# A change to a kernel

A Trainium2 kernel in raw Bass. Each change is traced through the code before it is run; then its result is given, and at the end why.

## The inputs

From the reference program:

~~~python
kernel_name = 'mk_decoder_postln_d2_seqx_r2_1117a1'
~~~

The reference program's inputs, by name, type and shape:

~~~text
x: float32 [8, 100, 512]
ctx_1024: float32 [8, 722, 512]
mask_BxS2_ik0: int32 [8, 722]
L0_attn_lmlg: float32 [512]
L0_attn_theta: float32 [512]
L0_attn_last_conv_init: float32 [512]
L0_xattn_Wq: float32 [512, 512]
L0_xattn_bq: float32 [512]
L0_xattn_Wk: float32 [512, 512]
L0_xattn_bk: float32 [512]
L0_xattn_Wv: float32 [512, 512]
L0_xattn_bv: float32 [512]
L0_xattn_Wo: float32 [512, 512]
L0_xattn_bo: float32 [512]
L0_ffn_U1: float32 [512, 128]
L0_ffn_V1: float32 [128, 2048]
L0_ffn_b1: float32 [2048]
L0_ffn_U2: float32 [2048, 128]
L0_ffn_V2: float32 [128, 512]
L0_ffn_b2: float32 [512]
L1_attn_Wq: float32 [512, 512]
L1_attn_Wk: float32 [512, 512]
L1_attn_Wv: float32 [512, 512]
L1_attn_Wo: float32 [512, 512]
L1_attn_gn_weight: float32 [512]
L1_attn_gn_bias: float32 [512]
L1_xattn_Wq: float32 [512, 512]
L1_xattn_Wkv: float32 [512, 1024]
L1_xattn_Wproj: float32 [512, 512]
L1_xattn_bproj: float32 [512]
L1_ffn_w1_w: float32 [2048, 512]
L1_ffn_w1_s: float32 [2048]
L1_ffn_w2_w: float32 [2048, 512]
L1_ffn_w2_s: float32 [2048]
L1_ffn_h1_w: float32 [2048, 2048]
L1_ffn_h1_s: float32 [2048]
L1_ffn_h2_w: float32 [2048, 2048]
L1_ffn_h2_s: float32 [2048]
L1_ffn_w3_w: float32 [512, 2048]
L1_ffn_w3_s: float32 [512]
~~~

## The kernel

This version passes the check below. Parts that the changes do not touch are left out, as marked.

~~~python
import concourse.bass as bass
from concourse import mybir
from contextlib import ExitStack
from collections import namedtuple
NB, T, D = 8, 100, 512
KEYS = 722
H, HD = 16, 32
P = 128
C = D // P
TOK = NB * T
HALF = TOK // 2
G = H // C
# ... lines 13 to 17 left out
KA = 512
HALVES = ((0, 362), (362, KEYS - 362))
PIECES = ((0, KA), (KA, KEYS - KA))
KC = 128
NKC = -(-KEYS // KC)
# ... lines 23 to 29 left out
for _n, _k in COLUMNS:
    COL_AT[_n] = sum(k for _, k in COLUMNS[:len(COL_AT)])
NCOL = sum(k for _, k in COLUMNS)
LN_CONV, LN_ATT0, LN_FFN0, LN_RET, LN_ATT1, LN_FFN1 = (NB * i for i in range(6))
BLOCKS = {}
_n = 0
for _name, _k in [("wk0", 2), ("wv0", 2), ("wq0", 2), ("wo0", 2), ("u1", 1), ("v1", 2), ("u2", 2), ("v2", 1),
                  ("rq", 2), ("rk", 2), ("rv", 2), ("ro", 2), ("wk1", 2), ("wv1", 2), ("wq1", 2), ("wo1", 2),
                  ("w12", M), ("h1", 2 * M), ("h2", 2 * M), ("w3", 2 * C)]:
    BLOCKS[_name] = _n
    _n += _k
Pair = namedtuple("Pair", "hi lo")
# ... lines 42 to 47 stand in the diff
R_UNITS = 4 * C
def key_rows(j):
    return min(KC, KEYS - j * KC)
def decoder_kernel(nc, d):
    fp32, f32r, i32 = mybir.dt.float32, mybir.dt.float32r, mybir.dt.int32
    ACT, ALU, AX = mybir.ActivationFunctionType, mybir.AluOpType, mybir.AxisListType
    top = [-(-nc.sbuf_base // 64) * 64]
    LIMIT = nc.sbuf_usable_end
    def at(name, shape, dt):
        n = 4
        for x in shape[1:]:
            n *= x
        t = nc.alloc_sbuf_tensor_at(name, shape, dt, offset=top[0])
        top[0] += -(-n // 32) * 32
        assert top[0] <= LIMIT, (name, top[0], LIMIT)
        return t
# ... lines 64 to 66 left out
    with ctx:
# ... lines 68 to 70 left out
        x_res = at("x_res", [T, NB, D], fp32)
        ident = at("ident", [P, P], fp32)
        cols = at("cols", [P, NCOL], fp32)
        y = at("y", [T, 2, D], fp32)
# ... lines 75 to 79 left out
        shared_end = top[0]
        xT = pair("xT", [P, C, TOK])
        resid = at("resid", [T, 2, D], fp32)
        rows = at("rows", [T, 3, D], fp32)
        sel = at("sel", [H, C, P], fp32)
        phase_at = top[0]
        wkv_at = top[0]
        wk, wv = pair("wk", [P, C, D]), pair("wv", [P, C, D])
        wqo_at = top[0]
        wqo = pair("wqo", [P, C, D])
        craw_at = top[0]
        ctx_raw = at("ctx_raw", [P, 2, KEYS], fp32)
        cT_at = top[0]
        cT = pair("cT", [P, C, KEYS])
        vv_at = top[0]
        vv = pair("vv", [P, NKC, D])
# ... lines 96 to 101 stand in the diff
        mask_raw = at("mask_raw", [T, KEYS], i32)
        rsum = at("rsum", [T, H], fp32)
        rinv = at("rinv", [T, P], fp32)
        nmax = at("nmax", [T, 2], fp32)
        pmax = at("pmax", [T, 2], fp32)
# ... lines 107 to 109 left out
        top[0] = shared_end
# ... lines 111 to 113 left out
        assert top[0] <= shared_end + 2 * 4 * C * TOK
        top[0] = conv_at
# ... lines 116 to 120 left out
        top[0] = shared_end
        acc = at("acc", [P, C, TOK], fp32)
        top[0] = wkv_at
        v1, u2 = pair("v1", [P, FF]), pair("u2", [P, M, RANK])
        assert top[0] <= wqo_at
        top[0] = cT_at
        u1, v2 = pair("u1", [P, C, RANK]), pair("v2", [P, D])
        f_p, f_q = pair("f_p", [P, TOK]), pair("f_q", [P, TOK])
        assert top[0] <= vv_at
        top[0] = vv_at
        f_act, f_g = at("f_act", [P, 4, HALF], fp32), pair("f_g", [P, 4, HALF])
        assert top[0] <= kT_at
        top[0] = wkv_at
        qk = [at("q_rope", [P, C, TOK], fp32), at("k_rope", [P, C, TOK], fp32)]
        kb, xb = pair("kb", [P, C, T]), pair("xb", [P, C, T])
        assert top[0] <= wqo_at
        top[0] = wqo_at
        rqo = pair("rqo", [P, C, D])
        assert top[0] <= craw_at
        ctab, stab = at("ctab", [P, T], fp32), at("stab", [P, T], fp32)
        rotm = at("rotm", [P, P], fp32)
        assert top[0] <= cT_at
        top[0] = cT_at
        qbd = pair("qbd", [P, C, G, T])
        vb = pair("vb", [T, D])
        r_o, r_oT = at("r_o", [P, C, T], fp32), pair("r_oT", [P, C, T])
        assert top[0] <= vv_at
        top[0] = vv_at
        decay = at("decay", [T, H, T], fp32)
        p_raw, pb = at("p_raw", [T, 2, G * T], fp32), pair("pb", [T, 2, G * T])
        gd, gsq = at("gd", [T, D], fp32), at("gsq", [T, D], fp32)
        gsum, gneg, gvar = (at(n, [T, H], fp32) for n in ("gsum", "gneg", "gvar"))
        gsum2, geps, groot = (at(n, [T, H], fp32) for n in ("gsum2", "geps", "groot"))
        assert top[0] <= kT_at
        top[0] = kT_at
        rk, rv = pair("rk", [P, C, D]), pair("rv", [P, C, D])
        cosx, sinx = at("cosx", [P, 2, HALF], fp32), at("sinx", [P, 2, HALF], fp32)
        top[0] = shared_end
# ... lines 159 to 164 left out
        psS = [ps("psS0", 2 * KA), ps("psS1", 2 * KA)]
        psT = ps("psT", 2 * KA)
        psO = ps("psO", KA)
        psJ = ps("psJ", KA)
        ln_bank = [psO[:, :], psJ[:, :]]
        bank4 = [t[:, i:i + KA] for i in (0, KA) for t in psS]
        tx_bank = bank4
        bank4b = [psT[:, 0:KA], psT[:, KA:2 * KA], psO[:, :], psJ[:, :]]
        consts_in, conv_in, x_in, small_ready = sem("consts_in"), sem("conv_in"), sem("x_in"), sem("small_ready")
        raw_in = [sem("raw_in0"), sem("raw_in1")]
        w_hi, w_split = sem("w_hi"), sem("w_split")
        dve_chain, act_chain = sem("dve_chain"), sem("act_chain")
        ln_in, ln_y, ln_stat, ln_mv = sem("ln_in"), sem("ln_y"), sem("ln_stat"), sem("ln_mv")
        ln_eps, ln_rstd, ln_x = sem("ln_eps"), sem("ln_rstd"), sem("ln_x")
        tx_mm, tx_hi, tx_lo = sem("tx_mm"), sem("tx_hi"), sem("tx_lo")
        conv_done = sem("conv_done")
        out_done = sem("out_done")
# ... lines 182 to 188 stand in the diff
        R = sems("ret_", "tables_in q_mm q_raw rot_mm cos sin rope zero kb_hi k_ready x_ready q_hi q_ready v_mm v_hi "
                         "v_lo s_mm decayed p_hi p_lo pv_mm g_sum g_mean g_dev g_sq g_sum2 g_eps g_root g_norm to_mm "
                         "o_affine o_hi o_lo")
        E = sems("ffn1_", "blk_used w_mm silu gated g_hi g_lo m_mm act conv_hi conv_lo")
        mx_raw, apart = sem("mx_raw"), sem("apart")
        def wait(eng, s, v):
            if isinstance(v, int) and v <= 0:
                return
            eng.wait_ge(s, v)
        def wait_apart(eng, s, v):
            wait(eng, s, v)
            if not isinstance(v, int):
                eng.sem_inc(apart, 1)
        def block_parts(name, i, w):
            n = BLOCKS[name] + i
            tall = w.hi.shape[1] if len(w.hi.shape) == 3 else 1
            wide = min(BLK, w.hi.shape[-1] * tall)
            src = raw[:, n % 2, 0:wide]
            if len(w.hi.shape) == 2:
                sl = slice(wide * i, wide * (i + 1))
                return w.hi[:, sl], w.lo[:, sl], src
            k = wide // w.hi.shape[-1]
            sl = slice(k * i, k * (i + 1))
            return w.hi[:, sl, :], w.lo[:, sl, :], src.rearrange("p (a b) -> p a b", a=k)
# ... lines 213 to 223 left out
        def _(sp):
            def blocks(name, k0, k):
                for i in range(k0, k0 + k):
                    n = BLOCKS[name] + i
                    wait(sp, w_split, n - 1)
                    sp.dma_start(raw[:, n % 2, :], d[name][i]).then_inc(raw_in[n % 2], 16)
            def context(a, b, cs):
                for c in cs:
# ... lines 232 to 237 stand in the diff
                    with nc.sync.Fori(1, NB) as b:
                        context(a, b, range(C))
                        sp.wait_ge(a.mask_done, b)
                        sp.dma_start(mask_raw[:, :], d["mask"][bass.ds(b, 1), :].broadcast_to([T, KEYS]))\
                          .then_inc(a.mask_in, 16)
                else:
                    with nc.sync.Fori(1, NB) as b:
                        context(a, b, range(C))
            sp.dma_start(cols[:, :], d["cols"]).then_inc(conv_in, 16)
            sp.dma_start(kvec[:, :, :], d["kvec"]).then_inc(conv_in, 16)
            blocks("wk0", 0, 2)
# ... lines 249 to 260 stand in the diff
            for n, k in (("u1", 1), ("v1", 2), ("u2", 2), ("v2", 1), ("rq", 2), ("rk", 2), ("rv", 2)):
                blocks(n, 0, k)
            sp.wait_ge(F.h_mm, 2 * M)
            sp.wait_ge(F.acc_mm, 2 * M)
            for t, n in ((ctab, "cos"), (stab, "sin"), (rotm, "rotm"), (decay, "decay")):
                sp.dma_start(t[:], d[n]).then_inc(R.tables_in, 16)
# ... lines 267 to 276 stand in the diff
                for e in range(2):
                    sp.wait_ge(w_split, 2 * i + (BLOCKS["w12"] + e - 1))
                    sp.dma_start(raw[:, e, :], d["ffn"][bass.ds(2 * i + e, 1)].rearrange("a p n -> (a p) n"))\
                      .then_inc(raw_in[e], 16)
            for b in range(NB):
                sp.wait_ge(ln_x, LN_LAST + b + 1)
                sp.dma_start(d["out"][b], x_res[:, b, :]).then_inc(out_done, 16)
            sp.wait_ge(out_done, 16 * NB)
        @block.gpsimd
        def _(pool):
            def split_lo(name, i, w):
                n = BLOCKS[name] + i
                hi, lo, src = block_parts(name, i, w)
                pool.wait_ge(w_hi, n + 1)
# ... lines 291 to 297 stand in the diff
                nc.gpsimd.tensor_tensor(qs.lo[:, :, :], q_all[:, :, bass.ds(b * T, T)], qs.hi[:, :, :], ALU.subtract)\
                  .then_inc(a.qs_done, 1)
            def mask_bias(a, b):
                wait_apart(pool, a.mask_in, 16 * (b + 1))
                wait_apart(pool, a.maxed, H * b)
                nc.gpsimd.tensor_scalar(maskb[:, :], mask_raw[:, :], 0.0, MASKED, ALU.is_equal, ALU.mult)\
                  .then_inc(a.mask_done, 1)
            def root(n, s):
                wait_apart(pool, ln_mv, n + 1)
                nc.gpsimd.tensor_scalar(veps[:, s, :], mv[:, s, 1:2], EPS, None, ALU.add).then_inc(ln_eps, 1)
                wait_apart(pool, ln_eps, n + 1)
                nc.gpsimd.tensor_tensor(rstd[:, s, :], veps[:, s, :], mhalf[0:T, 0:1], ALU.pow).then_inc(ln_rstd, 1)
            def add_bias(row, b, s, n, done):
                wait_apart(pool, ln_y, n - (0 if s is None else 1))
                s = s or 0
                nc.gpsimd.tensor_tensor(resid[:, s, :], x_res[:, b, :],
                                        rows[:, row, :], ALU.add).then_inc(done, 1)
            def attention(L, row, base):
                a = A[L]
                def batch(b, last, first=False):
                    if not first:
                        root(base + b - 1, 0)
                    if not last:
# ... lines 321 to 323 left out
                        if L == 1:
                            mask_bias(a, b + 1)
                    elif L == 0:
# ... lines 327 to 333 left out
                root(base + NB - 1, 0)
# ... lines 335 to 339 left out
            for i in range(2):
                split_lo("wv0", i, wv)
# ... lines 342 to 344 left out
            for b in range(NB):
                root(LN_CONV + b, b % 2)
            pool.wait_ge(conv_done, C * (NB + 1))
            nc.gpsimd.memset(p[:, :, KEYS:PK], 0.0).then_inc(A[0].pad_done, 1)
# ... lines 349 to 356 left out
            for b in range(NB):
                add_bias(1, b, b % 2, LN_FFN0 + b, ffn0_resid)
                root(LN_FFN0 + b, b % 2)
# ... lines 360 to 383 left out
            def keys_lo(b):
                wait_apart(pool, R.kb_hi, b + 1)
                nc.gpsimd.tensor_tensor(kb.lo[:, :, :], qk[1][:, :, bass.ds(b * T, T)], kb.hi[:, :, :], ALU.subtract)\
                  .then_inc(R.k_ready, 1)
            def retention_pool(b, front, back, norm2):
# ... lines 389 to 402 stand in the diff
            retention_pool(0, True, False, False)
            retention_pool(1, True, True, False)
            with nc.gpsimd.Fori(2, NB - 1) as b:
                retention_pool(b, True, True, True)
            retention_pool(NB - 1, True, True, True)
            retention_pool(NB, False, True, True)
            for i in range(2):
                split_lo("wk1", i, wk)
            retention_pool(NB + 1, False, False, True)
            for i in range(2):
                split_lo("wv1", i, wv)
            for i in range(2):
                split_lo("wq1", i, wqo)
            pool.wait_ge(ln_in, LN_RET + NB)
            mask_bias(A[1], 0)
            nc.gpsimd.memset(p[:, :, KEYS:PK], 0.0).then_inc(A[1].pad_done, 1)
# ... lines 419 to 423 left out
            def ffn_lo(i):
                for e in range(2):
                    wait_apart(pool, w_hi, 2 * i + (BLOCKS["w12"] + e + 1))
                    nc.gpsimd.tensor_tensor(fw.lo[:, e, :], raw[:, e, :], fw.hi[:, e, :], ALU.subtract)\
                      .then_inc(w_split, 1)
# ... lines 429 to 431 left out
            for b in range(NB):
                root(LN_FFN1 + b, b % 2)
        @block.scalar
        def _(act):
            def transposed_hi(n, b):
                act.wait_ge(tx_mm, n + 1)
                nc.scalar.activation(xT.hi[:, :, b * T:(b + 1) * T],
                                     tx_bank[n % 4][:, 0:C * T].rearrange("p (c t) -> p c t", c=C), ACT.Copy)\
                  .then_inc(tx_hi, 1)
            def weights_hi(name, i, w):
                n = BLOCKS[name] + i
                hi, _, src = block_parts(name, i, w)
# ... lines 444 to 453 stand in the diff
            def queries(a, bias):
                for i in range(2 * C):
                    m, h = i // 2, i % 2
                    act.wait_ge(a.q_mm, i + 1)
                    src = psS[i % 2][:, (i // 2 % 2) * KA:(i // 2 % 2) * KA + HALF]
                    dst = q_all[:, m, h * HALF:(h + 1) * HALF]
                    if bias:
                        nc.scalar.activation(dst, src, ACT.Identity, bias=att_bq[:, m:m + 1], scale=SCALE)\
                          .then_inc(a.q_done, 1)
                    else:
                        nc.scalar.activation(dst, src, ACT.Copy, scale=SCALE).then_inc(a.q_done, 1)
            def keys_hi(L, b, g, i):
                a = A[L]
                k0, kn = HALVES[i]
                act.wait_ge(a.k_mm, 8 * b + 2 * g + i + 1)
                dst = kT.hi[:, g % 2, k0:k0 + kn]
                if L == 0:
                    nc.scalar.activation(dst, psJ[:, 0:kn], ACT.Identity, bias=col("bk", g)).then_inc(a.k_hi, 1)
                else:
                    nc.scalar.activation(dst, psJ[:, 0:kn], ACT.Copy).then_inc(a.k_hi, 1)
            def values_hi(a, b, j):
                act.wait_ge(a.v_mm, NKC * b + j + 1)
# ... lines 476 to 478 left out
                nc.scalar.activation(vv.hi[0:n, j, :], psS[j % 2][0:n, 0:D], ACT.Copy).then_inc(a.v_hi, 1)
            def attention(L):
                a = A[L]
                def exps(b, h):
                    act.wait_ge(a.maxed, H * b + h + 1)
                    src = psS[h % 2][0:T, 0:KEYS] if L == 0 else p[:, h % 2, 0:KEYS]
                    nc.scalar.activation(p[:, h % 2, 0:KEYS], src, ACT.Exp, bias=nmax[:, h % 2:h % 2 + 1],
                                         accum_out=rsum[:, h:h + 1]).then_inc(a.exped, 1)
                def probs_hi(b, h):
# ... lines 488 to 491 left out
                    for i in range(2):
                        nc.scalar.activation(
                            pT.hi[:, pr % 2, HK * i:HK * i + HK, (h % 2) * T:(h % 2 + 1) * T],
                            psT[:, KA * i:KA * i + HK * T].rearrange("p (k t) -> p k t", k=HK), ACT.Copy)\
                          .then_inc(a.pt_hi, 1)
                def batch(b, last):
                    for t in range(H + 1):
# ... lines 499 to 503 left out
                        if i < 2 and g < C and t < 12:
                            keys_hi(L, b, g, i)
                        if t >= H - 1 and not last:
                            keys_hi(L, b + 1, 0, t - H + 1)
                        if 10 <= t < 10 + C and not last:
                            context_hi(a, b + 1, t - 10)
                        if L == 0 and last and 10 <= t < 10 + len(FFN0_BLOCKS):
                            if t == 10:
                                act.wait_ge(a.v_mm, NKC * NB)
                                act.wait_ge(a.k_mm, 2 * C * NB)
                            n, i = FFN0_BLOCKS[t - 10]
                            weights_hi(n, i, FFN0_W[n])
# ... lines 516 to 520 left out
                    nc.scalar.activation(rT[:, :], psT[0:H, 0:T], ACT.Copy).then_inc(a.rt_copied, 1)
# ... lines 522 to 524 left out
                    act.wait_ge(a.o_biased if L == 0 else a.o_scaled, b + 1)
                    nc.scalar.activation(oT.hi[:, :, :], oraw[:, :, :], ACT.Copy).then_inc(a.o_hi, 1)
# ... lines 527 to 529 left out
                if L == 0:
# ... lines 531 to 537 left out
            for i in range(2):
                weights_hi("wk0", i, wk)
# ... lines 540 to 546 left out
            for i in range(2):
                weights_hi("wv0", i, wv)
            for i in range(2):
                keys_hi(0, 0, 0, i)
            for i in range(2):
                weights_hi("wq0", i, wqo)
            for j in range(NKC):
                values_hi(A[0], 0, j)
            for b in range(NB):
                act.wait_ge(ln_in, LN_CONV + b + 1)
                wait(act, ln_x, LN_CONV + b - 1)
                nc.scalar.activation(y[:, b % 2, :], ln_bank[b % 2][0:T, :], ACT.Copy).then_inc(ln_y, 1)
# ... lines 559 to 561 left out
            nc.scalar.activation(att_bq[:, :], cols4("bq", C), ACT.Copy, scale=SCALE).then_inc(act_chain, 1)
            act.wait_ge(act_chain, 4)
            queries(A[0], True)
            act.wait_ge(A[0].q_done, 2 * C)
            queries_hi(A[0], 0)
            for i in range(2):
                weights_hi("wo0", i, wqo)
            attention(0)
            act.wait_ge(ln_in, LN_ATT0 + NB)
            for i in range(2):
                weights_hi("rq", i, rqo)
            for b in range(NB):
                transposed_hi(LN_ATT0 + b, b)
            for i in range(2):
                weights_hi("rk", i, rk)
            for h in range(2):
                act.wait_ge(F.p_mm, h + 1)
                nc.scalar.activation(f_p.hi[:, h * HALF:(h + 1) * HALF], bank4[2 * h][:, 0:HALF], ACT.Copy)\
                  .then_inc(F.p_hi, 1)
            for u in range(2 * M):
# ... lines 582 to 585 left out
                if u in (8, 16):
                    weights_hi("rv", u // 8 - 1, rv)
            for h in range(2):
                act.wait_ge(F.acc_mm, 2 * M - 1 + h)
                nc.scalar.activation(f_q.hi[:, h * HALF:(h + 1) * HALF], bank4[2 * h][:, 0:HALF], ACT.Copy)\
# ... lines 591 to 593 left out
            for u in range(R_UNITS):
                m, h = u // 2 % C, u % 2
                act.wait_ge(R.q_mm, u + 1)
                nc.scalar.activation(qk[u // (2 * C)][:, m, h * HALF:(h + 1) * HALF], bank4[u % 4][:, 0:HALF],
                                     ACT.Copy).then_inc(R.q_raw, 1)
            def operands_hi(b):
                ts = bass.ds(b * T, T)
                wait_apart(act, R.v_mm, b)
                nc.scalar.activation(xb.hi[:, :, :], xT.hi[:, :, ts], ACT.Copy)
                nc.scalar.activation(xb.lo[:, :, :], xT.lo[:, :, ts], ACT.Copy).then_inc(R.x_ready, 1)
                wait_apart(act, R.s_mm, C * b)
                for j in range(G):
                    r = slice(HD * j, HD * (j + 1))
                    last = nc.scalar.activation(qbd.hi[r, :, j, :], qk[0][r, :, ts], ACT.Copy)
                last.then_inc(R.q_hi, 1)
                nc.scalar.activation(kb.hi[:, :, :], qk[1][:, :, ts], ACT.Copy).then_inc(R.kb_hi, 1)
            def probs_hi(b, g):
                act.wait_ge(R.decayed, C * b + g + 1)
                wait(act, R.pv_mm, C * b + g - 1)
                nc.scalar.activation(pb.hi[:, g % 2, :], p_raw[:, g % 2, :], ACT.Copy).then_inc(R.p_hi, 1)
            def ffn_hi(i, e):
                act.wait_ge(raw_in[e], 16 * i + 16 * (BLOCKS["w12"] // 2 + 1))
                nc.scalar.activation(fw.hi[:, e, :], raw[:, e, :], ACT.Copy).then_inc(w_hi, 1)
            def retention_act(b, front, back):
                if front:
                    act.wait_ge(R.v_mm, b + 1)
                    wait(act, R.pv_mm, C * b)
                    nc.scalar.activation(vb.hi[:, :], psT[0:T, 0:D], ACT.Copy).then_inc(R.v_hi, 1)
                    for g in range(3):
                        probs_hi(b, g)
                    if not (isinstance(b, int) and b == NB - 1):
                        operands_hi(b + 1)
                    probs_hi(b, 3)
                if back:
                    act.wait_ge(R.to_mm, b)
                    wait(act, R.o_lo, b - 1)
                    for c in range(C):
                        last = nc.scalar.activation(r_o[:, c, :], psJ[:, c * T:(c + 1) * T], ACT.Identity,
                                                    bias=col("gnb", c), scale=col("gnw", c))
                    last.then_inc(R.o_affine, 1)
                    act.wait_ge(R.o_affine, b)
                    nc.scalar.activation(r_oT.hi[:, :, :], r_o[:, :, :], ACT.Copy).then_inc(R.o_hi, 1)
            act.wait_ge(R.rope, R_UNITS)
            act.wait_ge(R.zero, 2)
            operands_hi(0)
            for i in range(2):
                weights_hi("ro", i, rqo)
            retention_act(0, True, False)
# ... lines 642 to 659 stand in the diff
                values_hi(A[1], 0, j)
            queries(A[1], False)
            act.wait_ge(A[1].q_done, 2 * C)
            queries_hi(A[1], 0)
            for i in range(2):
                weights_hi("wo1", i, wqo)
# ... lines 666 to 682 left out
            for stage, (name, steps, func) in enumerate((("h1s", M, ACT.Gelu), ("h2s", M, ACT.Gelu),
                                                         ("w3s", C, ACT.Copy))):
                if stage:
                    act.wait_ge(E.m_mm, 2 * M * stage)
                    act.wait_ge(E.act, 2 * M * stage)
                    for k in range(M):
                        nc.scalar.activation(hid.hi[:, k, :], h_act[:, k, :], ACT.Copy).then_inc(E.conv_hi, 1)
# ... lines 690 to 710 left out
        def _(dve):
# ... lines 712 to 716 left out
            def norm_stats(n, s, src):
                nc.vector.bn_stats(stats[:, s, :], src).then_inc(ln_stat, 1)
                wait_apart(dve, ln_stat, n + 1)
                nc.vector.bn_aggr(mv[:, s, :], stats[:, s, :]).then_inc(ln_mv, 1)
            def norm_apply(n, s, src, b):
                dve.wait_ge(ln_rstd, n + 1)
                nc.vector.tensor_scalar(x_res[:, b, :], src,
                                        mv[:, s, 0:1], rstd[:, s, :], ALU.subtract, ALU.mult).then_inc(ln_x, 1)
            def transposed_lo(n, b):
                dve.wait_ge(tx_hi, n + 1)
                sl = slice(b * T, (b + 1) * T)
                nc.vector.tensor_tensor(xT.lo[:, :, sl],
                                        tx_bank[n % 4][:, 0:C * T].rearrange("p (c t) -> p c t", c=C),
                                        xT.hi[:, :, sl], ALU.subtract).then_inc(tx_lo, 1)
            def keys_lo(L, b, g, i):
                a = A[L]
                k0, kn = HALVES[i]
                dve.wait_ge(a.k_hi, 8 * b + 2 * g + i + 1)
                hi, lo = kT.hi[:, g % 2, k0:k0 + kn], kT.lo[:, g % 2, k0:k0 + kn]
                if L == 0:
                    nc.vector.scalar_tensor_tensor(lo, psJ[:, 0:kn], col("bk", g), hi, ALU.add, ALU.subtract)\
                      .then_inc(a.k_lo, 1)
                else:
                    nc.vector.tensor_tensor(lo, psJ[:, 0:kn], hi, ALU.subtract).then_inc(a.k_lo, 1)
            def values_lo(a, b, j):
                dve.wait_ge(a.v_hi, NKC * b + j + 1)
                n = key_rows(j)
                nc.vector.tensor_tensor(vv.lo[0:n, j, :], psS[j % 2][0:n, 0:D], vv.hi[0:n, j, :], ALU.subtract)\
                  .then_inc(a.v_lo, 1)
            def attention(L, base):
                a = A[L]
                def head_max(b, h):
                    wait_apart(dve, a.s_mm, H * b + h + 1)
                    m = nmax[:, h % 2:h % 2 + 1]
                    if L == 0:
                        nc.vector.tensor_reduce(m, psS[h % 2][0:T, 0:KEYS], AX.X, ALU.max, negate=True)\
                          .then_inc(a.maxed, 1)
                    else:
                        if h == 0:
                            wait_apart(dve, a.mask_done, b + 1)
                        nc.vector.tensor_tensor_reduce(out=p[:, h % 2, 0:KEYS], in0=psS[h % 2][0:T, 0:KEYS],
# ... lines 758 to 763 left out
                def probs_lo(b, h):
                    pr = h // 2
                    for i in range(2):
                        dve.wait_ge(a.pt_hi, 2 * (H * b + h) + i + 1)
                        sl = (slice(None), pr % 2, slice(HK * i, HK * i + HK), slice((h % 2) * T, (h % 2 + 1) * T))
                        nc.vector.tensor_tensor(pT.lo[sl],
                                                psT[:, KA * i:KA * i + HK * T].rearrange("p (k t) -> p k t", k=HK),
                                                pT.hi[sl], ALU.subtract).then_inc(a.pt_lo, 1)
# ... lines 772 to 780 left out
                def batch(b, last, first=False):
# ... lines 782 to 823 left out
                    dve.wait_ge(ln_in, base + b + 1)
# ... lines 825 to 833 left out
                norm_apply(base + NB - 1, 0, y[:, 0, :], NB - 1)
# ... lines 835 to 865 left out
            for k in range(1, NB):
# ... lines 867 to 870 left out
                if k in (4, 5):
                    keys_lo(0, 0, 0, k - 4)
# ... lines 873 to 880 left out
            for b in range(NB):
                dve.wait_ge(ln_y, LN_CONV + b + 1)
                norm_stats(LN_CONV + b, b % 2, y[:, b % 2, :])
                if b >= 1:
                    norm_apply(LN_CONV + b - 1, (b - 1) % 2, y[:, (b - 1) % 2, :], b - 1)
            norm_apply(LN_CONV + NB - 1, (NB - 1) % 2, y[:, (NB - 1) % 2, :], NB - 1)
# ... lines 887 to 891 left out
            def norm(n, b, s, src, other):
                dve.wait_ge(ln_in, n + 1)
                dve.wait_ge(ln_x, n - 1 if s is not None else n)
                s = s or 0
                nc.vector.tensor_tensor(y[:, s, :], src, other, ALU.add).then_inc(ln_y, 1)
                dve.wait_ge(ln_y, n + 1)
                norm_stats(n, s, y[:, s, :])
            def norms(base, bank, other, before, transposed=False):
                for b in range(NB):
                    before(b)
                    norm(base + b, b, b % 2, bank(b), other(b))
                    if b >= 1:
                        norm_apply(base + b - 1, (b - 1) % 2, y[:, (b - 1) % 2, :], b - 1)
                    if transposed and b >= 4:
                        transposed_lo(base + b - 4, b - 4)
                norm_apply(base + NB - 1, (NB - 1) % 2, y[:, (NB - 1) % 2, :], NB - 1)
# ... lines 908 to 910 left out
            for h in range(2):
                dve.wait_ge(F.p_hi, h + 1)
                sl = slice(h * HALF, (h + 1) * HALF)
                nc.vector.tensor_tensor(f_p.lo[:, sl], bank4[2 * h][:, 0:HALF], f_p.hi[:, sl], ALU.subtract)\
                  .then_inc(F.p_lo, 1)
            for u in range(2 * M):
# ... lines 917 to 920 left out
                nc.vector.tensor_tensor(f_g.lo[:, u % 4, :], f_act[:, u % 4, :], f_g.hi[:, u % 4, :], ALU.subtract)\
                  .then_inc(F.h_lo, 1)
            for h in range(2):
                dve.wait_ge(F.q_hi, h + 1)
                sl = slice(h * HALF, (h + 1) * HALF)
                nc.vector.tensor_tensor(f_q.lo[:, sl], bank4[2 * h][:, 0:HALF], f_q.hi[:, sl], ALU.subtract)\
# ... lines 927 to 937 left out
            def query_blocks_lo(b):
                ts = bass.ds(b * T, T)
                dve.wait_ge(R.q_hi, b + 1)
                for j in range(G):
                    r = slice(HD * j, HD * (j + 1))
                    last = nc.vector.tensor_tensor(qbd.lo[r, :, j, :], qk[0][r, :, ts], qbd.hi[r, :, j, :],
                                                   ALU.subtract)
# ... lines 945 to 950 stand in the diff
                    wait(dve, R.p_lo, C * b + g - 1)
                    nc.vector.tensor_tensor(p_raw[:, g % 2, :], bank4[g][0:T, 0:G * T],
                                            decay[:, G * g:G * (g + 1), :].rearrange("t h s -> t (h s)"), ALU.mult)\
                      .then_inc(R.decayed, 1)
                def p_lo(g):
                    dve.wait_ge(R.p_hi, C * b + g + 1)
                    nc.vector.tensor_tensor(pb.lo[:, g % 2, :], p_raw[:, g % 2, :], pb.hi[:, g % 2, :], ALU.subtract)\
                      .then_inc(R.p_lo, 1)
                if back:
                    dve.wait_ge(R.pv_mm, C * b)
                    nc.vector.tensor_reduce(gsum[:, :], heads(psO[0:T, 0:D]), AX.X, ALU.add).then_inc(R.g_sum, 1)
                    dve.wait_ge(R.g_sum, b)
                    nc.vector.tensor_scalar(gneg[:, :], gsum[:, :], -1.0 / HD, None, ALU.mult).then_inc(R.g_mean, 1)
# ... lines 964 to 980 stand in the diff
                if front:
                    decayed(2)
                    p_lo(1)
                if back:
# ... lines 985 to 990 stand in the diff
                    if not (isinstance(b, int) and b == NB - 1):
                        query_blocks_lo(b + 1)
                    p_lo(3)
                if back:
                    dve.wait_ge(R.o_hi, b)
                    nc.vector.tensor_tensor(r_oT.lo[:, :, :], r_o[:, :, :], r_oT.hi[:, :, :], ALU.subtract)\
                      .then_inc(R.o_lo, 1)
            query_blocks_lo(0)
            retention_dve(0, True, False, False)
            retention_dve(1, True, True, False)
            with nc.vector.Fori(2, NB - 1) as b:
# ... lines 1002 to 1013 stand in the diff
            for j in range(NKC):
                values_lo(A[1], 0, j)
            attention(1, LN_ATT1)
            for b in range(NB):
                transposed_lo(LN_ATT1 + b, b)
            def gate(i, q, first=False):
                dve.wait_ge(E.silu, 4 * i + q + 1)
# ... lines 1021 to 1025 left out
            def gate_parts(i, q):
# ... lines 1027 to 1030 left out
                nc.vector.tensor_tensor(hid.lo[sl], gated[:, q % 2, :], hid.hi[sl], ALU.subtract).then_inc(E.g_lo, 1)
# ... lines 1032 to 1038 left out
            for k in range(2 * M):
                dve.wait_ge(E.conv_hi, k + 1)
                nc.vector.tensor_tensor(hid.lo[:, k % M, :], h_act[:, k % M, :], hid.hi[:, k % M, :], ALU.subtract)\
                  .then_inc(E.conv_lo, 1)
            norms(LN_FFN1, lambda b: ln_bank[b % 2][0:T, :], lambda b: x_res[:, b, :], lambda b: None)
        @block.tensor
        def _(pe):
            def keys(a, b, g, i):
                k0, kn = HALVES[i]
                wait(pe, a.k_lo, 8 * b + 2 * g + i)
                for c in range(C):
                    sl = slice(P * g, P * (g + 1))
                    mm = three(psJ[:, 0:kn], (wk.hi[:, c, sl], wk.lo[:, c, sl]),
                               (cT.hi[:, c, k0:k0 + kn], cT.lo[:, c, k0:k0 + kn]), c == 0, c == C - 1)
                mm.then_inc(a.k_mm, 1)
            def values(a, b, j):
                if j < 2:
                    wait(pe, a.exped, H * b)
                else:
                    pe.wait_ge(a.v_lo, NKC * b + j - 1)
                n, k0 = key_rows(j), KC * j
                for c in range(C):
                    mm = three(psS[j % 2][0:n, 0:D], (cT.hi[:, c, k0:k0 + n], cT.lo[:, c, k0:k0 + n]),
                               (wv.hi[:, c, :], wv.lo[:, c, :]), c == 0, c == C - 1)
                mm.then_inc(a.v_mm, 1)
            def transpose_x(n, b):
                pe.wait_ge(ln_x, n + 1)
                wait(pe, tx_lo, n - 3)
                for c in range(C):
                    mm = nc.tensor.transpose(tx_bank[n % 4][:, c * T:(c + 1) * T], x_res[:, b, c * P:(c + 1) * P],
                                             ident[0:T, 0:T])
                mm.then_inc(tx_mm, 1)
            def queries(a, w):
                for i in range(2 * C):
                    m, h = i // 2, i % 2
                    wait(pe, a.q_done, i - 3)
                    out = psS[i % 2][:, (i // 2 % 2) * KA:(i // 2 % 2) * KA + HALF]
# ... lines 1076 to 1079 left out
                    mm.then_inc(a.q_mm, 1)
            def attention(L, base):
                a = A[L]
                def scores(b, h):
                    g, j = divmod(h, G)
                    if h == 0:
                        pe.wait_ge(a.qs_done, b + 1)
                    if j == 0:
                        pe.wait_ge(a.k_lo, 8 * b + 2 * g + 2)
                    if h < 2:
                        pe.wait_ge(a.v_lo, NKC * (b + 1))
# ... lines 1091 to 1097 left out
                def transposes(b, h):
# ... lines 1099 to 1102 left out
                    for k in range(NKC):
                        mm = nc.tensor.transpose(psT[:, KA * (k // HK) + T * (k % HK):KA * (k // HK) + T * (k % HK) + T],
# ... lines 1105 to 1117 left out
                def batch(b, last):
                    for t in range(H + 1):
# ... lines 1120 to 1126 left out
                        if i < 2 and g < C and t < 12:
                            keys(a, b, g, i)
                        if t >= H - 1 and not last:
                            if t == H - 1:
                                pe.wait_ge(a.ctx_split, C * (b + 2))
                            keys(a, b + 1, 0, t - H + 1)
# ... lines 1133 to 1139 left out
                    nc.tensor.transpose(psT[:, 0:T], rinv[:, :], ident[0:T, 0:T]).then_inc(a.rt_mm, 1)
# ... lines 1141 to 1149 left out
                    if isinstance(b, int) and b == 0:
                        pe.wait_ge(w_split, BLOCKS[("wo0", "wo1")[L]] + 2)
# ... lines 1152 to 1155 left out
                    mm.then_inc(ln_in, 1)
# ... lines 1157 to 1162 left out
            pe.wait_ge(w_split, 2)
            pe.wait_ge(A[0].ctx_split, C)
            for i in range(2):
                keys(A[0], 0, 0, i)
            pe.wait_ge(w_split, 4)
# ... lines 1168 to 1170 left out
            for b in range(NB):
# ... lines 1172 to 1174 left out
                if b == 1:
                    pe.wait_ge(A[0].k_lo, 2)
# ... lines 1177 to 1179 left out
                mm.then_inc(ln_in, 1)
            for b in range(NB):
                if b == 0:
                    pe.wait_ge(A[0].v_lo, NKC)
                transpose_x(LN_CONV + b, b)
            pe.wait_ge(tx_lo, NB)
            pe.wait_ge(w_split, BLOCKS["wq0"] + 2)
# ... lines 1187 to 1189 left out
            pe.wait_ge(w_split, BLOCKS["v2"] + 1)
# ... lines 1191 to 1211 left out
            for b in range(NB + 3):
                if b < NB:
                    wait(pe, ln_y, LN_FFN0 + b - 1)
                    tk = slice(b * T, (b + 1) * T)
                    three(ln_bank[b % 2][0:T, :], (f_q.hi[:, tk], f_q.lo[:, tk]), (v2.hi[:, :], v2.lo[:, :]),
                          True, True).then_inc(ln_in, 1)
# ... lines 1218 to 1220 left out
            pe.wait_ge(w_split, BLOCKS["rk"] + 2)
            pe.wait_ge(R.tables_in, 64)
            for u in range(R_UNITS + 1):
                if u < R_UNITS:
# ... lines 1225 to 1231 left out
                    mm.then_inc(R.q_mm, 1)
# ... lines 1233 to 1240 left out
            def retention_pe(b, front, back):
                if front:
                    pe.wait_ge(R.x_ready, b + 1)
                    wait(pe, R.v_lo, b)
                    for c in range(C):
                        mm = three(psT[0:T, 0:D], (xb.hi[:, c, :], xb.lo[:, c, :]), (rv.hi[:, c, :], rv.lo[:, c, :]),
                                   c == 0, c == C - 1)
                    mm.then_inc(R.v_mm, 1)
# ... lines 1249 to 1254 left out
                def weighted(g):
                    pe.wait_ge(R.p_lo, C * b + g + 1)
                    if g == 0:
                        wait(pe, R.g_dev, b)
                        pe.wait_ge(R.v_lo, b + 1)
# ... lines 1260 to 1264 left out
                if front:
                    weighted(0)
                    weighted(1)
                if back:
# ... lines 1269 to 1272 left out
                if front:
                    weighted(2)
                    weighted(3)
                if back:
                    pe.wait_ge(R.o_lo, b)
                    wait(pe, ln_y, LN_RET + b - 1)
                    for c in range(C):
                        mm = three(psT[0:T, KA:KA + D], (r_oT.hi[:, c, :], r_oT.lo[:, c, :]),
                                   (rqo.hi[:, c, :], rqo.lo[:, c, :]), c == 0, c == C - 1)
                    mm.then_inc(ln_in, 1)
            pe.wait_ge(R.sin, R_UNITS)
            pe.wait_ge(w_split, BLOCKS["rv"] + 2)
            retention_pe(0, True, False)
# ... lines 1286 to 1299 stand in the diff
            pe.wait_ge(A[1].v_lo, NKC)
            pe.wait_ge(w_split, BLOCKS["wq1"] + 2)
            queries(A[1], wqo)
            attention(1, LN_ATT1)
            pe.wait_ge(tx_lo, LN_ATT1 + NB)
            def gate_units(i):
                for e in range(2):
                    pe.wait_ge(w_split, 2 * i + (BLOCKS["w12"] + e + 1))
                    for h in range(2):
                        q, tk = 2 * e + h, slice(h * HALF, (h + 1) * HALF)
                        if not isinstance(i, int):
# ... lines 1311 to 1322 left out
            for stage, (name, steps) in enumerate((("h1", M // 2), ("h2", M // 2), ("w3", C // 2))):
                def step(i, stage=stage, name=name):
                    for o in range(2):
                        for e in range(2):
                            pe.wait_ge(w_split, 4 * i + (BLOCKS[name] + 2 * o + e + 1))
                            if e == 0 and (stage or not isinstance(i, int)):
# ... lines 1329 to 1346 left out
            for b in range(NB):
# ... lines 1348 to 1351 left out
                mm.then_inc(ln_in, 1)
def kernel(**inputs):
# ... lines 1354 to 1358 left out
    def halves(w):
        return np.ascontiguousarray(feats(w, D).reshape(P, 2, BLK).transpose(1, 0, 2))
# ... lines 1361 to 1367 left out
    x = f["x"].reshape(TOK, D)
    arrays = {}
    arrays["xT"] = np.ascontiguousarray(x.T.reshape(C, P, TOK).transpose(1, 0, 2))
    arrays["ctxT"] = np.ascontiguousarray(f["ctx_1024"].reshape(NB * KEYS, D).T.reshape(C, P, NB * KEYS))
# ... lines 1372 to 1380 left out
    arrays["wk1"], arrays["wv1"] = halves(f["L1_xattn_Wkv"][:, :D]), halves(f["L1_xattn_Wkv"][:, D:])
    for n, m in (("rq", "Wq"), ("rk", "Wk"), ("rv", "Wv"), ("ro", "Wo")):
        arrays[n] = halves(f["L1_attn_" + m].T)
    for n, m in (("bo", "L0_xattn_bo"), ("b2", "L0_ffn_b2"), ("bproj", "L1_xattn_bproj")):
        arrays[n] = f[m].reshape(1, D)
# ... lines 1386 to 1415 left out
    d["out"] = nc.dram_tensor("out_dram", (NB, T, D), mybir.dt.float32, kind="ExternalOutput").ap()
# ... lines 1417 to 1419 left out
~~~

## The check

Each version is built for the chip and then run in the instruction-level simulator with its race detector on. The run must end, and the outputs must be finite and agree with the reference within bounds. A version can fail by a data race, a semaphore race, a deadlock, NaN or inf, wrong values, a read of memory that it has not written, or a refusal by the build. The simulator fills memory that was never written with NaN and refuses most reads of bytes that still belong to an earlier tile. The race detector takes semaphore waits and drains, with what follows from them, as order. Queue order serves between TensorE's matmuls and transposes, except in the row-tile case below; on another engine it does not order a compute instruction's write after an earlier compute instruction's read, whatever the distance. It also counts as data races, when nothing orders them, two engines on one PSUM bank and 32-partition quadrant, reads included; two matmuls from different row tiles of one tiling mode into one bank and quadrant; and two Pool instructions in which different Q7 cores both read or both write the same 16 partitions, the cores being counted from each operand's start partition. A wait on an engine's compute instruction covers its earlier compute instructions. Most reads of SBUF or PSUM bytes last written under another tensor's name are refused, padding included.

## Change 1, to the kernel above

~~~diff
--- before.py
+++ after.py
@@ -42,6 +42,7 @@
 LN_LAST = LN_FFN1
 CH_DEC, CH_ANG = 7, 16
 MASKED = -1e38
+EARLY = NB - 2
 LOWEST = -3e38
 FFN_PAIRS = M // 2 + 2 * M + C
 FFN0_BLOCKS = [("u1", 0), ("v1", 0), ("v1", 1), ("u2", 0), ("u2", 1), ("v2", 0)]
@@ -96,6 +97,9 @@
         kT_at = top[0]
         kT = pair("kT", [P, 2, KEYS])
         conv_at = top[0]
+        top[0] = kT_at
+        ctx_more = at("ctx_more", [P, 2, KEYS], fp32)
+        top[0] = conv_at
         q_all = at("q_all", [P, C, TOK], fp32)
         p = at("p", [T, 2, PK], fp32)
         maskb = at("maskb", [T, KEYS], fp32)
@@ -182,7 +186,7 @@
         ffn0_resid = sem("ffn0_resid")
         def sems(prefix, names):
             return namedtuple("Sems", names)(*[sem(prefix + n) for n in names.split()])
-        A = [sems(f"att{L}_", "ctx_in0 ctx_in1 ctx_hi ctx_split k_mm k_hi k_lo v_mm v_hi v_lo q_mm q_done qs_hi qs_done "
+        A = [sems(f"att{L}_", "ctx_in0 ctx_in1 more_in ctx_hi ctx_split k_mm k_hi k_lo v_mm v_hi v_lo q_mm q_done qs_hi qs_done "
                               "s_mm maxed exped t_mm pt_hi pt_lo pv_mm o_copied rinv_done rt_mm rt_copied rb_mm "
                               "o_scaled o_biased o_hi o_lo resid_done mask_in mask_done pad_done") for L in range(2)]
         F = sems("ffn0_", "p_mm p_hi p_lo h_mm h_act h_hi h_lo acc_mm q_hi q_lo")
@@ -232,6 +236,9 @@
                     wait(sp, a.ctx_split, 4 * b + c - 1)
                     sp.dma_start(ctx_raw[:, c % 2, :], d["ctxT"][c, :, bass.ds(b * KEYS, KEYS)])\
                       .then_inc((a.ctx_in0, a.ctx_in1)[c % 2], 16)
+            def context_more(a):
+                for c in range(2, C):
+                    sp.dma_start(ctx_more[:, c % 2, :], d["ctxT"][c, :, 0:KEYS]).then_inc(a.more_in, 16)
             def attention_loads(L):
                 a = A[L]
                 if L == 1:
@@ -249,12 +256,12 @@
             context(A[0], 0, (0,))
             sp.dma_start(cin[:, :, :], d["xT"]).then_inc(x_in, 16)
             context(A[0], 0, (1,))
+            context_more(A[0])
             sp.dma_start(ident[:, :], d["ident"]).then_inc(consts_in, 16)
             sp.dma_start(sel[:, :, :], d["sel"]).then_inc(consts_in, 16)
             for i, n in enumerate(("bo", "b2", "bproj")):
                 sp.dma_start(rows[:, i, :], d[n][:, :].broadcast_to([T, D])).then_inc(consts_in, 16)
             blocks("wv0", 0, 2)
-            context(A[0], 0, (2, 3))
             blocks("wq0", 0, 2)
             blocks("wo0", 0, 2)
             attention_loads(0)
@@ -267,10 +274,10 @@
             blocks("ro", 0, 2)
             sp.wait_ge(R.rope, R_UNITS)
             context(A[1], 0, (0, 1))
+            context_more(A[1])
             sp.dma_start(mask_raw[:, :], d["mask"][0:1, :].broadcast_to([T, KEYS])).then_inc(A[1].mask_in, 16)
             for n in ("wk1", "wv1", "wq1"):
                 blocks(n, 0, 2)
-            context(A[1], 0, (2, 3))
             blocks("wo1", 0, 2)
             attention_loads(1)
             with nc.sync.Fori(0, FFN_PAIRS) as i:
@@ -291,7 +298,8 @@
                 nc.gpsimd.tensor_tensor(lo, src, hi, ALU.subtract).then_inc(w_split, 1)
             def context_lo(a, b, c):
                 wait_apart(pool, a.ctx_hi, 4 * b + c + 1)
-                nc.gpsimd.tensor_tensor(cT.lo[:, c, :], ctx_raw[:, c % 2, :], cT.hi[:, c, :], ALU.subtract)\
+                src = ctx_more if isinstance(b, int) and b == 0 and c >= 2 else ctx_raw
+                nc.gpsimd.tensor_tensor(cT.lo[:, c, :], src[:, c % 2, :], cT.hi[:, c, :], ALU.subtract)\
                   .then_inc(a.ctx_split, 1)
             def queries_lo(a, b):
                 wait_apart(pool, a.qs_hi, b + 1)
@@ -389,14 +397,14 @@
                 if back:
                     wait_apart(pool, R.g_dev, b)
                     nc.gpsimd.tensor_tensor(gsq[:, :], gd[:, :], gd[:, :], ALU.mult).then_inc(R.g_sq, 1)
-                if norm2:
-                    root(LN_RET + b - 2, 0)
                 if back:
                     wait_apart(pool, R.g_sum2, b)
                     nc.gpsimd.tensor_scalar(geps[:, :], gsum2[:, :], 1.0 / HD, EPS, ALU.mult, ALU.add)\
                       .then_inc(R.g_eps, 1)
                     wait_apart(pool, R.g_eps, b)
                     nc.gpsimd.tensor_tensor(groot[:, :], geps[:, :], mhalf[0:T, :], ALU.pow).then_inc(R.g_root, 1)
+                if norm2:
+                    root(LN_RET + b - 2, 0)
                 if front and not (isinstance(b, int) and b == NB - 1):
                     keys_lo(b + 1)
             keys_lo(0)
@@ -444,10 +452,17 @@
                 act.wait_ge(raw_in[n % 2], 16 * (n // 2 + 1))
                 nc.scalar.activation(hi, src, ACT.Copy).then_inc(w_hi, 1)
             def context_hi(a, b, c):
-                act.wait_ge((a.ctx_in0, a.ctx_in1)[c % 2], 16 * (2 * b + c // 2 + 1))
+                src = ctx_raw
+                if not isinstance(b, int) or b:
+                    act.wait_ge((a.ctx_in0, a.ctx_in1)[c % 2], 16 * (2 * b + c // 2))
+                elif c < 2:
+                    act.wait_ge((a.ctx_in0, a.ctx_in1)[c], 16)
+                else:
+                    act.wait_ge(a.more_in, 32)
+                    src = ctx_more
                 if c == 0:
                     wait(act, a.k_mm, 2 * C * b)
-                nc.scalar.activation(cT.hi[:, c, :], ctx_raw[:, c % 2, :], ACT.Copy).then_inc(a.ctx_hi, 1)
+                nc.scalar.activation(cT.hi[:, c, :], src[:, c % 2, :], ACT.Copy).then_inc(a.ctx_hi, 1)
             def queries_hi(a, b):
                 wait_apart(act, a.s_mm, H * b)
                 nc.scalar.activation(qs.hi[:, :, :], q_all[:, :, bass.ds(b * T, T)], ACT.Copy).then_inc(a.qs_hi, 1)
@@ -642,18 +657,19 @@
             with nc.scalar.Fori(1, NB - 1) as b:
                 retention_act(b, True, True)
             retention_act(NB - 1, True, True)
+            for b in range(EARLY):
+                transposed_hi(LN_RET + b, b)
             for i in range(2):
                 weights_hi("wk1", i, wk)
-            retention_act(NB, False, True)
-            for i in range(2):
-                weights_hi("wv1", i, wv)
-            act.wait_ge(ln_in, LN_RET + NB)
             for c in range(C):
                 context_hi(A[1], 0, c)
-            for b in range(NB):
+            retention_act(NB, False, True)
+            for i in range(2):
+                weights_hi("wv1", i, wv)
+            for i in range(2):
+                keys_hi(1, 0, 0, i)
+            for b in range(EARLY, NB):
                 transposed_hi(LN_RET + b, b)
-            for i in range(2):
-                keys_hi(1, 0, 0, i)
             for i in range(2):
                 weights_hi("wq1", i, wqo)
             for j in range(NKC):
@@ -945,6 +961,10 @@
                 last.then_inc(R.q_ready, 1)
             heads = lambda t: t.rearrange("t (h e) -> t h e", h=H)
             spread = lambda t: t[:, :].unsqueeze(2).to_broadcast([T, H, HD])
+            def first_context_lo(c):
+                dve.wait_ge(A[1].ctx_hi, c + 1)
+                nc.vector.tensor_tensor(cT.lo[:, c, :], (ctx_more if c >= 2 else ctx_raw)[:, c % 2, :], cT.hi[:, c, :],
+                                        ALU.subtract).then_inc(A[1].ctx_split, 1)
             def retention_dve(b, front, back, norm2):
                 def decayed(g):
                     dve.wait_ge(R.s_mm, C * b + g + 1)
@@ -964,17 +984,14 @@
                     dve.wait_ge(R.g_mean, b)
                     nc.vector.tensor_tensor(heads(gd[:, :]), heads(psO[0:T, 0:D]), spread(gneg), ALU.add)\
                       .then_inc(R.g_dev, 1)
-                if norm2:
-                    norm(LN_RET + b - 2, b - 2, None, psT[0:T, KA:KA + D], x_res[:, b - 2, :])
                 if front:
                     dve.wait_ge(R.v_hi, b + 1)
                     nc.vector.tensor_tensor(vb.lo[:, :], psT[0:T, 0:D], vb.hi[:, :], ALU.subtract).then_inc(R.v_lo, 1)
                     decayed(0)
                     decayed(1)
-                if front:
                     p_lo(0)
                 if norm2:
-                    norm_apply(LN_RET + b - 2, 0, y[:, 0, :], b - 2)
+                    norm(LN_RET + b - 2, b - 2, None, psT[0:T, KA:KA + D], x_res[:, b - 2, :])
                 if back:
                     dve.wait_ge(R.g_sq, b)
                     nc.vector.tensor_reduce(gsum2[:, :], heads(gsq[:, :]), AX.X, ALU.add).then_inc(R.g_sum2, 1)
@@ -985,6 +1002,12 @@
                     dve.wait_ge(R.g_root, b)
                     nc.vector.tensor_tensor(heads(gd[:, :]), heads(gd[:, :]), spread(groot), ALU.mult)\
                       .then_inc(R.g_norm, 1)
+                if norm2:
+                    norm_apply(LN_RET + b - 2, 0, y[:, 0, :], b - 2)
+                if back and not front:
+                    for n in range(EARLY):
+                        transposed_lo(LN_RET + n, n)
+                    first_context_lo(0)
                 if front:
                     decayed(3)
                     p_lo(2)
@@ -1002,12 +1025,11 @@
                 retention_dve(b, True, True, True)
             retention_dve(NB - 1, True, True, True)
             retention_dve(NB, False, True, True)
+            dve.wait_ge(ln_in, LN_RET + NB)
+            for c in range(1, C):
+                first_context_lo(c)
             retention_dve(NB + 1, False, False, True)
-            for c in range(C):
-                dve.wait_ge(A[1].ctx_hi, c + 1)
-                nc.vector.tensor_tensor(cT.lo[:, c, :], ctx_raw[:, c % 2, :], cT.hi[:, c, :], ALU.subtract)\
-                  .then_inc(A[1].ctx_split, 1)
-            for b in range(NB):
+            for b in range(EARLY, NB):
                 transposed_lo(LN_RET + b, b)
             for i in range(2):
                 keys_lo(1, 0, 0, i)
@@ -1286,14 +1308,16 @@
             pe.wait_ge(w_split, BLOCKS["ro"] + 2)
             with nc.tensor.Fori(1, NB) as b:
                 retention_pe(b, True, True)
+            for b in range(EARLY):
+                transpose_x(LN_RET + b, b)
             retention_pe(NB, False, True)
-            for b in range(NB):
+            pe.wait_ge(w_split, BLOCKS["wk1"] + 2)
+            pe.wait_ge(A[1].ctx_split, C)
+            for i in range(2):
+                keys(A[1], 0, 0, i)
+            for b in range(EARLY, NB):
                 transpose_x(LN_RET + b, b)
             pe.wait_ge(tx_lo, LN_RET + NB)
-            pe.wait_ge(w_split, BLOCKS["wk1"] + 2)
-            pe.wait_ge(A[1].ctx_split, C)
-            for i in range(2):
-                keys(A[1], 0, 0, i)
             pe.wait_ge(w_split, BLOCKS["wv1"] + 2)
             for j in range(NKC):
                 values(A[1], 0, j)
~~~

### Trace

1. The hunks, in the diff's order.
- `EARLY = NB - 2` = 6.
- `ctx_more` [P, 2, KEYS] fp32 is placed at `kT_at`; the cursor returns to `conv_at`.
- Each layer gains the semaphore `more_in`.
- SP: `context_more` loads chunks 2 and 3 of batch 0 into `ctx_more`. The two later `context(A[L], 0, (2, 3))` calls go.
- Pool: `context_lo` picks its source; `root(LN_RET + b - 2, 0)` moves behind `g_root`.
- ACT: `context_hi` has new counts. The tail of the retention runs six transposes, wk1, the contexts, `retention_act(NB)`, wv1, `keys_hi`, then two transposes.
- DVE: `norm` and `norm_apply` move later inside `retention_dve`; six `transposed_lo` and `first_context_lo(0)` go into its NB call; contexts 1 to 3 precede the NB+1 call; then `transposed_lo` for 6 and 7.
- PE: six `transpose_x` come before `retention_pe(NB)`; the `keys` pair precedes the last two.

2. Space and overlay of `ctx_more`. It has 2·722·4 = 5776 bytes, padded to 5792, the size of `kT.hi`, so it stays below `conv_at`. In layer 0 nothing printed uses those bytes earlier. `keys_hi` writes `kT.hi` only after `k_mm`, and PE first executes `pe.wait_ge(A[0].ctx_split, C)`, which follows all reads of `ctx_more`. In layer 1 the bytes lie within `rk.hi` (8192 bytes). SP has passed `sp.wait_ge(R.rope, R_UNITS)`, which follows the projections that read `rk`. No clash there.

3. Do the load counts still fit? Batch 0 gives `ctx_in0` and `ctx_in1` 16 each. For b = 1, c = 0 the wait is 16·2 = 32 and the semaphore reaches 16 + 16. For c = 2 it is 48, the third load. `more_in` gets two DMAs and is waited at the full 32, so partial increments do not matter; the Trainium skill says only the full sum shows landed data. The b = 1 load of slot 0 waits `ctx_split` 3, later than every batch 0 reader of that slot. Counts agree.

4. May ACT write `cT.hi` before `retention_act(NB)`? `cT.hi` takes bytes 0..11552 from `cT_at`; `qbd` takes 0..12800, `vb` 12800..16896, `r_o` 16896..18496, `r_oT` up to 21696. ACT has waited `R.decayed` 4·7 + 4 = 32 in `probs_hi(7, 3)`. That follows `s_mm` 32, the last read of `qbd`. The `r_o` and `r_oT` writes of `retention_act(8)` lie above `cT.hi`. Ordered.

5. May DVE write `cT.lo` that early? Chunk 0 is 11552..14440: the end of `qbd.lo` and part of `vb.hi`. `dve.wait_ge(R.pv_mm, C * b)` with b = 8 gives 32, so PE has finished with `vb`. Chunks 1 to 3 touch `vb`, `r_o` and `r_oT`; `dve.wait_ge(ln_in, LN_RET + NB)` = 32 follows PE's output projection, which itself waited `o_lo` 8. That covers the `r_o` reads too.

6. Early transposes and banks. PE reaches them after `weighted(3)`, which waited `p_lo` 32, so every `decayed` read of `bank4` is over. `transpose_x(24..27)` needs `tx_lo` 21..24, already reached. n = 28 needs `tx_lo` 25, from `transposed_lo(24)` in `retention_dve(8)`. `ln_x` up to 30 comes from `retention_dve(7)`. The ACT writes of `xT.hi` come after its own `xT` reads through `x_ready`, PE, and the `decayed` wait.

7. Does `retention_dve(8)` get as far as `transposed_lo(24)`? Its `norm(30)` needs `ln_in` 31, given by `retention_pe(7)` ahead of the six transposes. Pool gives `g_sq`, `g_root` and then `root(30)`, in the order in which DVE asks. ACT gives `tx_hi` 25..30. `first_context_lo(0)` needs `ctx_hi` 1, which ACT gives after wk1; wk1 needs only SP's loads and ro's splits. PE's `retention_pe(8)` then gets `g_norm` 8, ACT gets `to_mm` 8, DVE gets `o_hi` 8, PE gets `o_lo` 8 and `ln_y` 31. `ln_in` reaches 32. This stretch runs.

8. The middle trips with `norm` moved: in `retention_dve(b)`, `p_lo(0)` needs only `decayed(0)` and ACT, and PE's projection for b waits `ln_y` LN_RET + b - 1, which the moved `norm` supplies without needing that projection. `norm_apply` waits `ln_rstd`, and Pool's `root` comes right after `g_root`, which DVE also takes first. No loop of waits.

9. The new order after `retention_pe(8)`. DVE does contexts 1 to 3, so `ctx_split` is 4; Pool splits wk1. PE enters `keys(A[1], 0, 0, 0)`: `wait(pe, a.k_lo, 8 * b + 2 * g + i)` asks 0, so it runs and `k_mm` = 1. `psJ` is free, since ACT's read of it precedes `o_lo` 8.

10. Next, `keys(A[1], 0, 0, 1)` asks for `A[1].k_lo` ≥ 1. Who raises it? In the printed code only DVE's `keys_lo(1, ...)`, first called in `for i in range(2): keys_lo(1, 0, 0, i)`. On DVE that loop stands after `for b in range(EARLY, NB): transposed_lo(LN_RET + b, b)`. `transposed_lo(30, 6)` executes `dve.wait_ge(tx_hi, n + 1)` = 31. `tx_hi` stands at 30 after the six early ones.

11. Could ACT raise `tx_hi` to 31? Its tail is `keys_hi(1, 0, 0, i)` for i = 0, 1, and only then `transposed_hi(30, 6)`. `keys_hi` with i = 1 waits `k_mm` ≥ 2, which PE owes. Even with that passed, `transposed_hi(30)` needs `tx_mm` 31, and PE's `transpose_x(LN_RET + 6, 6)` stands behind the blocked `keys(.., 1)`. So PE waits for DVE (`k_lo` 1), DVE for ACT (`tx_hi` 31), and ACT for PE (`k_mm` 2).

12. Does anything outside the cycle break it? The old PE order ran all eight transposes before `keys`, matching DVE's order; PE and ACT were reordered here, while on DVE `keys_lo` stayed last. Each engine executes its own stream in order, so a blocked wait holds what follows. Pool and SP increment none of `k_lo`, `tx_hi` and `k_mm` in the printed lines.

13. Weighing: the overlays, counts and bank reuse close on lines quoted above, and no earlier race was found. The three-way wait is met on every schedule, at the second `keys` of layer 1, with `k_lo` at 0, `tx_hi` at 30 and `k_mm` at 1. The forecast is a deadlock.

Verdict before the run: it deadlocks (chance of passing: 3 in 100).

### Result

The version deadlocked.

~~~text
DeadlockException: Deadlock detected!
simulate(): machine quiescent with 53 timeline(s) still parked — deadlock:
  core 0 I-1887: parked on SemWait { wait: SyncWait { sync_type: semaphore, id: 163, ant_name: Some("att1_k_mm"), wait_mode: sem_ge_imm, wait_value: Some(2), wait_reg: None }, receive_overhead_ns: 8 }
  core 0 I-285: parked on SemWait { wait: SyncWait { sync_type: semaphore, id: 107, ant_name: Some("w_split"), wait_mode: sem_ge_imm, wait_value: Some(27), wait_reg: None }, receive_overhead_ns: 0 }
  core 0 I-4243: parked on SemWait { wait: SyncWait { sync_type: semaphore, id: 118, ant_name: Some("tx_hi"), wait_mode: sem_ge_imm, wait_value: Some(31), wait_reg: None }, receive_overhead_ns: 7 }
[cut]
~~~

## Trying a fix

Steps 10 and 11 found it: `att1_k_mm` ≥ 2 is ACT's `keys_hi` and `tx_hi` ≥ 31 is DVE's `transposed_lo(30, 6)`. `w_split` ≥ 27 is SP's consequent wait before `wo1`; PE's `k_lo` line is cut. DVE must run `keys_lo` before the last two `transposed_lo`.

~~~diff
--- before.py
+++ after.py
@@ -1030,8 +1030,8 @@
                 first_context_lo(c)
             retention_dve(NB + 1, False, False, True)
+            for i in range(2):
+                keys_lo(1, 0, 0, i)
             for b in range(EARLY, NB):
                 transposed_lo(LN_RET + b, b)
-            for i in range(2):
-                keys_lo(1, 0, 0, i)
             for j in range(NKC):
                 values_lo(A[1], 0, j)
~~~

`keys_lo` for i = 0 needs only `k_hi` 1, so `k_lo` 1 releases PE's second `keys`, then `k_mm` 2 releases ACT and both pass to transposes 30 and 31. The NB+1 norm still precedes, giving `ln_x` 32. `kT.lo` lies in `rk`, read long before, and `psJ` and the transpose banks differ. No count or space changes. The remaining risk is a race after this point that the deadlock hid. Chance of passing: 85 in 100.

The patched version passed the check.

The run confirms that one order of keys and transposes on PE, ACT and DVE ends the deadlock; the race that the forecast feared did not appear. The patched version was not run on a chip. The swap cures the fault: it adds no wait and only moves `keys_lo` ahead of the last two `transposed_lo` on DVE. The early transposes, `ctx_more` and the earlier keys all stay. It is not the only mend: with the last two transposes put back ahead of the keys on both PE and ACT, the orders would agree as well, but the earlier keys would be given up.

## Why change 1 failed

Engines that hand work to each other through semaphores must run the shared blocks in orders whose waits close no cycle, because each executes its own stream in order and a blocked wait holds all that follows. Before the change PE, ACT and DVE all ran the eight transposes first and the keys afterwards, which protected these lines. The change put the keys ahead of transposes 30 and 31 on PE and ACT, and left DVE with those transposes first.

A chip would hang as well: per the Trainium skill, "Debugging Trainium Hangs", an unsatisfiable set of semaphore waits is one of the usual causes of a kernel hang. Not run on a chip.

The trace in hindsight. The forecast of a deadlock was right, and steps 10 and 11 decided it.

The body of `pair` is left out, so steps 2, 4 and 5, which place hi before lo, rest on that layout. Step 7 relies partly on left-out Pool and PE lines. The patched version keeps every overlay and early transpose and passes, which settles those doubts for the simulator.

To carry over. When a block of work with semaphore waits is moved ahead of another on some engines, list the order of both blocks on every engine that shares them, and look for one engine that still runs them the old way round. Different orders deadlock only where the waits close a cycle, so follow the waits from the engine that differs.
